# Multi-head graph attention with online softmax over rounds of gathered neighbours

A Trainium2 kernel in raw Bass, and a series of changes to it. Each change is traced through the code, then its result is given.

`prepare` projects the node features into `kv_rows` and `node_rows`, sorts the edge keys, orders the nodes and leaves the tables that the rounds read. Each round takes up to `C` neighbours per node: VectorE and TensorE plan `step_tab`, then every step handles `G` neighbours for the 128 nodes of one tile. In a step GpSimd gathers rows into one of `U` slots of `kv`, the sync queue loads `q`, VectorE forms scores, running maxima and weighted values, ScalarE computes indices, exponentials and the last neighbour's weighted values, and TensorE adds the neighbours into `sum_ps`. VectorE rescales `acc` by the change of maximum and adds `sum_ps`, with `s`, `pv` and `sum_ps` double-buffered. Counting semaphores such as `prod_made`, `exp_made`, `acc_scaled` and `acc_added`, raised once per step, order the engines and also VectorE against itself.

## The inputs

The reference program's inputs, by name, type and shape:

~~~text
x: float32 [12500, 256]
src: int32 [200000]
dst: int32 [200000]
L0_gnn_Wq: float32 [256, 256]
L0_gnn_bq: float32 [256]
L0_gnn_Wk: float32 [256, 256]
L0_gnn_bk: float32 [256]
L0_gnn_Wv: float32 [256, 256]
L0_gnn_bv: float32 [256]
L0_gnn_Wo: float32 [256, 256]
L0_gnn_bo: float32 [256]
~~~

## The kernel

This version passes the check below. Parts that the changes do not touch are left out, as marked.

~~~python
from contextlib import ExitStack
import concourse.bass as bass
from concourse import mybir
P = 128
N, D, E = 12500, 256, 200000
HEADS = 8
HD = D // HEADS
TILES = (N + P - 1) // P
NP = TILES * P
QW = D + 1
VW = HEADS * (HD + 1)
KVW = D + VW
PW = 3 * D
BW = PW + D
R = 4
EP = 125
EF = E // EP
FBITS, PBITS = 11, 7
SF = 1 << FBITS
HALF, QUARTER = SF // 2, SF // 4
SLOTS = P * SF
ROW_SHIFT = 14
COL_MASK = (1 << ROW_SHIFT) - 1
KEY_BASE = 0x20000000
SENTINEL = KEY_BASE | (COL_MASK << ROW_SHIFT)
CH = 320
CHUNKS = EF // CH
POOL_HOTS = 28
CLIP = 1022
G = 3
QR = 2 * R
BP = 65
C = 39
TAB = TILES + 1
U = 6
V = G - 1
B = 6
STEPS = C // G + (E // P + (TILES - 1) * (G - 1)) // G
LOOPS = (STEPS - 2) // B
assert B % 2 == 0 and B % U == 0
NEG = -3.0e30
M0 = -1.0e30
SCALE = HD ** -0.5
EPS = 1e-5
RUNG = 14
assert TILES % RUNG == 0 and C % G == 0 and EF % CH == 0
F32, I32, BF16 = mybir.dt.float32, mybir.dt.int32, mybir.dt.bfloat16
ALU = mybir.AluOpType
ACT = mybir.ActivationFunctionType
AX = mybir.AxisListType
def prepare(nc, sem, x_rows, xT, src, dst, wT, bias, woT, kv_rows, node_rows, edge_keys, q_perm,
            ident, ones, upper, bias_parts, ones_b, wo_sb, node_id, start_f, tile_deg, gmax_i):
    with ExitStack() as ps:
        def sb(name, shape, dtype=F32):
            return ps.enter_context(nc.sbuf_tensor(name, shape, dtype))
        def pp(name, shape, dtype=F32):
            return ps.enter_context(nc.psum_tensor(name, shape, dtype))
        A = [sb("sort_a", [P, SF]), sb("sort_b", [P, SF])]
        src_sb = sb("src_sb", [EP, EF], I32)
        dst_sb = A[1][0:EP, 0:EF].bitcast(I32)
        hi_b, lo_b = sb("hi_b", [EP, EF], BF16), sb("lo_b", [EP, EF], BF16)
        hot_hi, hot_lo = sb("hot_hi", [EP, TILES, CH], BF16), sb("hot_lo", [EP, P, CH], BF16)
        digit = hot_hi[:, 0:2 * EF // CH, :].rearrange("p v e -> p (v e)").bitcast(I32)
        early_f = hot_lo[0:BP, :, :].rearrange("p v e -> p (v e)")
        bias_f, part = early_f[:, 0:2 * BW].bitcast(F32), early_f[:, 2 * BW:3 * BW]
        w_sb = sb("w_sb", [P, 2, PW])
        xt_sb = sb("xt_sb", [P, R, 2, P])
        kv_st, q_st = sb("kv_st", [P, R, KVW]), sb("q_st", [P, R, D])
        qg = kv_st[:, :, :].rearrange("p r w -> p (r w)").rearrange("p (r w) -> p r w", r=QR)
        pid, gray, sgn_i = sb("pid", [P, 1], I32), sb("gray", [P, 1], I32), sb("sgn_i", [P, 9], I32)
        sgn = sb("sgn", [P, 9])
        O = [sb("ord_a", [P, P]), sb("ord_b", [P, P])]
        nid_f, deg, excl = sb("nid_f", [P, P]), sb("deg", [P, P]), sb("excl", [P, P])
        start_i, ord_i = sb("start_i", [P, P], I32), sb("ord_i", [P, P], I32)
        row_sum, row_max, row_off, gmax_f = (sb(x, [P, 1]) for x in ("row_sum", "row_max", "row_off", "gmax_f"))
        hist_ps, misc_ps = pp("hist_ps", [P, 512]), pp("misc_ps", [P, 512])
        kv_ps = [pp("kv_ps0", [P, 512]), pp("kv_ps1", [P, 512])]
        q_ps = [pp("q_ps0", [P, 512]), pp("q_ps1", [P, 512])]
        T_ps = [pp("T_ps0", [P, QUARTER]), pp("T_ps1", [P, QUARTER])]
        src_in, dst_in, w_in, bias_in, wo_in, consts, digits = (
            sem(x) for x in ("src_in", "dst_in", "w_in", "bias_in", "wo_in", "consts", "digits"))
        hots_made, pool_hots_made, hot_used = sem("hots_made"), sem("pool_hots_made"), sem("hot_used")
        sort_done = sem("sort_done")
# ... lines 84 to 91 left out
        SPAN = range(FBITS + 1, FBITS + PBITS + 1)
        HOT_AT = {1: 0, 5: 1, 7: 2, 8: 3, 9: 4}
        ORDER_AT = 10
        BODIES = TILES // R
        EARLY, MIDDLE = [3, 3, 2, 2, 0], 4
        AFTER_TURN = {1: 1, 3: 1, 5: 1, 9: 1}
        AFTER_PHASE = {13: 1, 14: 1, 15: 2, 16: 2}
# ... lines 99 to 102 left out
        with nc.Block() as block:
# ... lines 104 to 107 left out
                def did(ins, who="edges"):
                    n[0] += 1
                    mine[who] = n[0]
                    ins.then_inc(sort_done, 1)
                def settle(who="edges"):
                    dve.wait_ge(sort_done, mine[who])
                def stage(bufs, c, lo, width, bit):
                    a, b = (bufs[x][:, lo:lo + width].rearrange("p (m two j) -> p m two j", two=2, j=1 << bit) for x in (c, 1 - c))
                    settle()
                    did(dve.tensor_tensor(b[:, :, 0, :], a[:, :, 0, :], a[:, :, 1, :], ALU.min))
                    beside()
                    did(dve.tensor_tensor(b[:, :, 1, :], a[:, :, 0, :], a[:, :, 1, :], ALU.max))
                    beside()
                    return 1 - c
                def flip(t, by=-1.0):
                    settle()
                    did(dve.tensor_scalar(t, t, by, None, ALU.mult))
                def flip_after(t, width, k):
                    w = (width - 1).bit_length()
                    if k < w - 1:
                        flip(t[:, 0:width].rearrange("p (m w) -> p m w", w=4 << k)[:, :, 1 << k:3 << k])
                    elif k == w - 1:
                        flip(t[:, 0:width // 2], sgn[:, 7:8])
                        flip(t[:, width // 2:width], sgn[:, 8:9])
                def hot_chunk(c):
                    if c:
                        dve.wait_ge(hot_used, c)
                    for v in range(P):
                        dve.tensor_scalar(hot_lo[:, v, :], lo_b[:, c * CH:(c + 1) * CH], float(v), None, ALU.is_equal)
                    for v in range(POOL_HOTS, TILES):
                        last = dve.tensor_scalar(hot_hi[:, v, :], hi_b[:, c * CH:(c + 1) * CH], float(v), None, ALU.is_equal)
                    last.then_inc(hots_made, 1)
# ... lines 140 to 185 left out
                    def did_(ins):
                        did(ins, "nodes")
                    def settle_():
                        settle("nodes")
# ... lines 190 to 281 left out
                def beside():
                    if begun[0]:
                        next(ordering, None)
# ... lines 285 to 341 left out
                def load_x(t, j):
                    sp.dma_start(xt_sb[:, j, :, :], xT[:, :, bass.ds(t * P, P)]).then_inc(xt_in[j], 16)
                def store_rows(t, j):
                    sp.wait_ge(kv_staged, t + 1)
                    sp.dma_start(kv_rows[bass.ds(t * P, P), :], kv_st[:, j, :]).then_inc(kv_out[j], 16)
                    sp.dma_start(node_rows[bass.ds(t * P, P), 0:D], q_st[:, j, :]).then_inc(q_out[j], 16)
# ... lines 348 to 362 left out
                def store_q(t, j, turn):
                    sp.wait_ge(qg_in[j], 16 * turn + 16)
                    sp.dma_start(q_perm[bass.ds(t * P, P), :], qg[:, j, 0:D]).then_inc(qg_out[j], 16)
# ... lines 366 to 381 left out
            def _(pool):
# ... lines 383 to 405 left out
                def take_starts(u):
                    most = min(R, TILES - u)
                    for t in range(u, u + most):
                        pool.wait_ge(qg_in[t % QR], 16 * (t // QR) + 16)
                    pool.tensor_copy(start_f[:, u:u + most].unsqueeze(2), qg[:, u % QR:u % QR + most, D:QW].bitcast(I32)).then_inc(start_taken, 1)
                for t in range(TILES):
# ... lines 412 to 414 left out
                    pool.indirect_dma_start(out=qg[:, t % QR, 0:QW], out_offset=None, in_=node_rows,
                                            in_offset=bass.IndirectOffsetOnAxis(ap=node_id[:, t:t + 1], axis=0),
                                            bounds_check=NP - 1, oob_is_err=False).then_inc(qg_in[t % QR], 16)
                    if t >= QR - 1 and t % R == R - 1:
                        take_starts(t - QR + 1)
                for u in range(TILES // R * R - R, TILES, R):
                    take_starts(u)
            @block.tensor
            def _(pe):
                def count_chunk(c):
                    pe.wait_ge(hots_made, c + 1)
                    pe.wait_ge(pool_hots_made, c + 1)
                    for e in range(CH):
                        last = pe.matmul(hist_ps[0:TILES, 0:P], hot_hi[:, :, e], hot_lo[:, :, e],
                                         start=c == 0 and e == 0, stop=c == CHUNKS - 1 and e == CH - 1)
                    last.then_inc(hot_used, 1)
                def project(t, j, turn, first=False):
                    pe.wait_ge(xt_in[j], 16 * turn + 16)
                    if not first:
                        pe.wait_ge(kv_staged, t - 1)
                    for ps, a, b in ((kv_ps[j % 2], 0, 2 * D), (q_ps[j % 2], 2 * D, PW)):
                        for kc in range(2):
                            pe.matmul(ps[:, 0:b - a], xt_sb[:, j, kc, :], w_sb[:, kc, a:b], start=kc == 0, stop=False)
                        last = pe.matmul(ps[:, 0:b - a], ones_b[:, :], bias_parts[:, a:b], start=False, stop=True)
                    last.then_inc(kv_made, 1)
                def project_bodies(a, b):
                    if a == 0:
                        for j in range(R):
                            project(j, j, 0, first=j < 2)
                    if b > max(a, 1):
                        with pe.Fori(max(a, 1), b) as i:
                            for j in range(R):
                                project(i * R + j, j, i)
# ... lines 448 to 460 left out
                def turn_quarter(k, way, r):
                    count = 8 * (k - SPAN[0]) + 4 * (way == "back") + r
                    pe.wait_ge(sort_done, at[k, way, r // 2])
                    if count >= 2:
                        pe.wait_ge(unturned, count - 1)
                    a = A[halves[k - SPAN[0]][way == "back"][0]]
                    for b in range(QUARTER // P):
                        last = pe.transpose(T_ps[r % 2][:, b * P:(b + 1) * P],
                                            a[:, r * QUARTER + b * P:r * QUARTER + (b + 1) * P], ident[:, :])
                    last.then_inc(turned, 1)
# ... lines 471 to 482 left out
            def _(act):
                def stage_rows(t, j, turn, first=False):
                    act.wait_ge(kv_made, t + 1)
                    if not first:
                        act.wait_ge(kv_out[j], 16 * turn)
                        act.wait_ge(q_out[j], 16 * turn)
                    act.activation(kv_st[:, j, 0:D], kv_ps[j % 2][:, 0:D], ACT.Copy)
                    act.activation(kv_st[:, j, D:KVW].rearrange("p (g w) -> p g w", w=HD + 1)[:, :, 0:HD],
                                   kv_ps[j % 2][:, D:2 * D].rearrange("p (g w) -> p g w", w=HD), ACT.Copy)
                    act.activation(q_st[:, j, :], q_ps[j % 2][:, 0:D], ACT.Copy, scale=SCALE).then_inc(kv_staged, 1)
                def stage_bodies(a, b):
                    if a == 0:
                        for j in range(R):
                            stage_rows(j, j, 0, first=True)
                    if b > max(a, 1):
                        with act.Fori(max(a, 1), b) as i:
                            for j in range(R):
                                stage_rows(i * R + j, j, i)
                act.wait_ge(sort_done, at["ones"])
                stage_bodies(0, sum(EARLY) + MIDDLE)
                def unturn_quarter(k, way, r):
                    act.wait_ge(turned, 8 * (k - SPAN[0]) + 4 * (way == "back") + r + 1)
                    b = A[halves[k - SPAN[0]][way == "back"][1]]
                    act.activation(b[:, r * QUARTER:(r + 1) * QUARTER], T_ps[r % 2][:, :], ACT.Copy).then_inc(unturned, 1)
# ... lines 507 to 514 left out
def bounded(eng, value, most):
    return eng.snap(value).with_bounds(min_val=0, max_val=most)
def gnn_kernel(nc, x_rows, xT, src, dst, wT, bias, woT, out):
    with ExitStack() as ctx:
        def sb(name, shape, dtype=F32):
            return ctx.enter_context(nc.sbuf_tensor(name, shape, dtype))
        def sem(name):
            return ctx.enter_context(nc.semaphore(name))
        kv_rows = nc.dram_tensor("kv_rows", (NP, KVW), F32).ap()
        node_rows = nc.dram_tensor("node_rows", (NP, QW), F32).ap()
        edge_keys = nc.dram_tensor("edge_keys", (SLOTS, 1), I32).ap()
        q_perm = nc.dram_tensor("q_perm", (TAB * P, D), F32).ap()
# ... lines 527 to 534 left out
                ident, ones, upper, bias_parts, ones_b, wo_sb, node_id, start_f, tile_deg, gmax_i)
        acc = sb("acc", [P, TAB * VW])
        runmax = sb("runmax", [P, TAB * HEADS])
        cols, mask = sb("cols", [P, TAB, C], I32), sb("mask", [P, TAB, C])
        step_tab = sb("step_tab", [1, STEPS + 1], I32)
        round_base = sb("round_base", [P, 1])
        acc_zeroed = sem("acc_zeroed")
        CUTS = TAB * VW * 3 // 10, TAB * VW * 6 // 10
        with nc.Block() as block:
            @block.vector
            def _(dve):
                dve.memset(acc[:, 0:CUTS[0]], 0.0)
                dve.memset(runmax[:, :], M0)
                dve.memset(round_base[:, :], 0.0)
                dve.memset(mask[:, TILES, :], NEG)
                dve.memset(cols[:, TILES, :], 0).then_inc(acc_zeroed, 1)
            @block.gpsimd
            def _(pool):
                pool.memset(acc[:, CUTS[0]:CUTS[1]], 0.0).then_inc(acc_zeroed, 1)
            @block.scalar
            def _(act):
                act.activation(acc[:, CUTS[1]:], ones[:, 0:1].to_broadcast([P, TAB * VW - CUTS[1]]), ACT.Copy,
                               scale=0.0).then_inc(acc_zeroed, 1)
        gmax = nc.values_load(gmax_i[0:1, 0:1], min_val=1, max_val=E)
        with nc.Fori(0, (gmax + (C - 1)) // C):
            one_round(nc, sem, kv_rows, edge_keys, q_perm, ident, ones, upper, node_id, start_f, tile_deg,
                      acc, runmax, cols, mask, step_tab, round_base)
        finish(nc, sem, out, x_rows, ident, bias_parts, ones_b, wo_sb, node_id, acc)
def one_round(nc, new_sem, kv_rows, edge_keys, q_perm, ident, ones, upper, node_id, start_f, tile_deg,
              acc, runmax, cols, mask, step_tab, round_base):
    used = []
    def sem(name):
        used.append(new_sem(name))
        return used[-1]
    with ExitStack() as ps:
        def sb(name, shape, dtype=F32):
            return ps.enter_context(nc.sbuf_tensor(name, shape, dtype))
        def pp(name, shape, dtype=F32):
            return ps.enter_context(nc.psum_tensor(name, shape, dtype))
        run_at = sb("run_at", [P, TILES], I32)
        rows = sb("rows", [P, RUNG, C], I32)
        rem, nsteps, ends = sb("rem", [P, 1]), sb("nsteps", [P, 1]), sb("ends", [P, 1])
        thresh = sb("thresh", [P, C // G])
        tile_tab = sb("tile_tab", [1, STEPS], I32)
        idx = sb("idx", [P, U, G], I32)
        kv = sb("kv", [P, U, G, KVW])
        q = sb("q", [P, U, D])
        prod = sb("prod", [P, G, D])
        s = sb("s", [P, 2, (G + 1) * HEADS])
        pv = sb("pv", [P, 2, G * VW])
        room = pv[:, :, :].rearrange("p b w -> p (b w)")
        step_f, past, tile_f = room[:, 0:STEPS], room[:, STEPS:2 * STEPS], kv[0:1, U - 1, :, :].rearrange("p g w -> p (g w)")[:, 0:STEPS]
        place_f = prod[0:1, :, :].rearrange("p g d -> p (g d)")[:, 0:STEPS]
        tab_ps = [pp("tab_ps0", [1, 512]), pp("tab_ps1", [1, 512]), pp("tab_ps2", [1, 512]), pp("tab_ps3", [1, 512])]
        end_ps = pp("end_ps", [P, 512])
        sum_ps = [pp("sum_ps0", [P, 512]), pp("sum_ps1", [P, 512])]
        plan = sem("plan")
        iotas, ends_made, counts_made, tab_ready = sem("iotas"), sem("ends_made"), sem("counts_made"), sem("tab_ready")
        runs_in = [sem(f"runs_in{i}") for i in range(TILES // RUNG)]
        run_at_ready, runs_ready = sem("run_at_ready"), sem("runs_ready")
        idx_ready, kv_in, q_in = sem("idx_ready"), [sem(f"kv_in{j}") for j in range(U)], [sem(f"q_in{j}") for j in range(U)]
        prod_made, scored, old_copied, masked, max_made, diffs_made = (
            sem(x) for x in ("prod_made", "scored", "old_copied", "masked", "max_made", "diffs_made"))
        exp_made, pv_made, last_made, acc_scaled, summed, acc_added = (
            sem(x) for x in ("exp_made", "pv_made", "last_made", "acc_scaled", "summed", "acc_added"))
        CUT = 512
        pieces = [(a, min(a + CUT, STEPS)) for a in range(0, STEPS, CUT)]
        at = {}
        with nc.Block() as block:
            @block.vector
            def _(dve):
                n = [0]
                def did(ins):
                    n[0] += 1
                    ins.then_inc(plan, 1)
                def settle():
                    dve.wait_ge(plan, n[0])
                did(dve.tensor_scalar(rem[:, :], round_base[:, :], -1.0, None, ALU.mult))
                dve.tensor_scalar(run_at[:, :], start_f[:, :], round_base[:, :], float(SLOTS - C), ALU.add, ALU.min).then_inc(run_at_ready, 1)
                settle()
                did(dve.tensor_scalar(rem[:, :], tile_deg[:, :], rem[:, :], float(C), ALU.add, ALU.min))
                dve.wait_ge(iotas, 2)
                settle()
                did(dve.tensor_scalar(thresh[:, :], thresh[:, :], rem[:, :], None, ALU.is_lt))
                settle()
                did(dve.tensor_reduce(nsteps[:, :], thresh[:, :], AX.X, ALU.add))
                at["nsteps"] = n[0]
                dve.wait_ge(ends_made, 1)
                did(dve.tensor_copy(ends[:, :], end_ps[:, 0:1]))
                settle()
                did(dve.tensor_scalar(past, step_f, ends[:, :], None, ALU.is_ge))
                at["past"] = n[0]
                dve.wait_ge(counts_made, 1)
                for j, (a, b) in enumerate(pieces):
                    did(dve.tensor_copy(tile_f[:, a:b], tab_ps[2 * j][:, 0:b - a]))
                    did(dve.tensor_tensor(place_f[:, a:b], step_f[0:1, a:b], tab_ps[2 * j + 1][:, 0:b - a], ALU.subtract))
                settle()
                did(dve.tensor_copy(tile_tab[:, :], tile_f))
                did(dve.tensor_scalar(place_f, place_f, float(G), float(C - G), ALU.mult, ALU.min))
                settle()
                did(dve.scalar_tensor_tensor(place_f, tile_f, float(C), place_f, ALU.mult, ALU.add))
                settle()
                did(dve.scalar_tensor_tensor(place_f, place_f, float(P), tile_f, ALU.mult, ALU.add))
                settle()
                did(dve.memset(step_tab[:, STEPS:], TILES))
                settle()
                dve.tensor_copy(step_tab[:, 0:STEPS], place_f).then_inc(tab_ready, 1)
                for r in range(TILES // RUNG):
                    dve.wait_ge(runs_in[r], 16 * RUNG)
                    part = cols[:, r * RUNG:(r + 1) * RUNG, :]
                    mpart = mask[:, r * RUNG:(r + 1) * RUNG, :]
                    did(dve.tensor_scalar(rows[:, :, :], part, ROW_SHIFT, COL_MASK, ALU.logical_shift_right, ALU.bitwise_and))
                    did(dve.tensor_scalar(part, part, COL_MASK, None, ALU.bitwise_and))
                    settle()
                    did(dve.tensor_tensor(mpart, rows[:, :, :],
                                          node_id[:, r * RUNG:(r + 1) * RUNG].unsqueeze(2).to_broadcast([P, RUNG, C]), ALU.not_equal))
                    settle()
                    did(dve.tensor_scalar(mpart, mpart, NEG, None, ALU.mult))
                settle()
                dve.tensor_scalar(round_base[:, :], round_base[:, :], float(C), None, ALU.add).then_inc(runs_ready, 1)
                mflat = mask[:, :, :].rearrange("p t c -> p (t c)")
                def score(k, j, turn):
                    dve.wait_ge(kv_in[j], 16 * G * turn + 16 * G)
                    dve.wait_ge(q_in[j], 16 * turn + 16)
                    dve.tensor_tensor(prod[:, :, :], kv[:, j, :, 0:D], q[:, j, :].unsqueeze(1).to_broadcast([P, G, D]),
                                      ALU.mult).then_inc(prod_made, 1)
                def score_sum(k, b, peeled=False):
                    dve.wait_ge(prod_made, k + 1)
                    if not peeled:
                        dve.wait_ge(last_made, k - 1)
                    dve.tensor_reduce(s[:, b, 0:G * HEADS], prod[:, :, :].rearrange("p g (h d) -> p (g h) d", d=HD),
                                      AX.X, ALU.add).then_inc(scored, 1)
                def mask_scores(k, b, col, tile):
                    dve.tensor_copy(s[:, b, G * HEADS:], runmax[:, bass.ds(tile * HEADS, HEADS)]).then_inc(old_copied, 1)
                    dve.wait_ge(scored, k + 1)
                    sv = s[:, b, 0:G * HEADS].rearrange("p (g h) -> p g h", h=HEADS)
                    dve.tensor_tensor(sv, sv, mflat[:, bass.ds(col, G)].unsqueeze(2).to_broadcast([P, G, HEADS]), ALU.add).then_inc(masked, 1)
                def maxima(k, b, tile):
                    m = runmax[:, bass.ds(tile * HEADS, HEADS)]
                    dve.wait_ge(tab_ready, 1)
                    dve.wait_ge(old_copied, k + 1)
                    dve.wait_ge(masked, k + 1)
                    dve.tensor_reduce(m, s[:, b, :].rearrange("p (g h) -> p h g", h=HEADS), AX.X, ALU.max).then_inc(max_made, 1)
                def differences(k, b, tile):
                    m = runmax[:, bass.ds(tile * HEADS, HEADS)]
                    dve.wait_ge(max_made, k + 1)
                    sa = s[:, b, :].rearrange("p (g h) -> p g h", h=HEADS)
                    dve.tensor_tensor(sa, sa, m.unsqueeze(1).to_broadcast([P, G + 1, HEADS]), ALU.subtract).then_inc(diffs_made, 1)
                def weigh(k, j, b, peeled=False):
                    dve.wait_ge(exp_made, k + 1)
                    if not peeled:
                        dve.wait_ge(summed, k - 1)
                    dve.tensor_tensor(pv[:, b, 0:V * VW].rearrange("p (g h w) -> p g h w", g=V, w=HD + 1),
                                      kv[:, j, 0:V, D:KVW].rearrange("p g (h w) -> p g h w", w=HD + 1),
                                      s[:, b, 0:V * HEADS].rearrange("p (g h) -> p g h", h=HEADS).unsqueeze(3).to_broadcast([P, V, HEADS, HD + 1]),
                                      ALU.mult).then_inc(pv_made, 1)
                def scale_acc(k, b, tile, first=False):
                    if not first:
                        dve.wait_ge(acc_added, k)
                    dve.wait_ge(exp_made, k + 1)
                    at_tile = acc[:, bass.ds(tile * VW, VW)].rearrange("p (h w) -> p h w", w=HD + 1)
                    dve.tensor_tensor(at_tile, at_tile,
                                      s[:, b, G * HEADS:].unsqueeze(2).to_broadcast([P, HEADS, HD + 1]), ALU.mult).then_inc(acc_scaled, 1)
                def add_sum(k, b, tile):
                    dve.wait_ge(acc_scaled, k + 1)
                    dve.wait_ge(summed, k + 1)
                    at_tile = acc[:, bass.ds(tile * VW, VW)]
                    dve.tensor_tensor(at_tile, at_tile, sum_ps[b][:, 0:VW], ALU.add).then_inc(acc_added, 1)
                dve.wait_ge(tab_ready, 1)
                dve.wait_ge(runs_ready, 1)
                tile_r = [dve.alloc_register(f"tile_{b}") for b in range(3)]
                col_r = [dve.alloc_register(f"col_{b}") for b in range(3)]
                def look_up(k, c):
                    v = dve.value_load(step_tab[0:1, bass.ds(k, 1)], min_val=0, max_val=TAB * C * P - 1)
                    dve.reg_mov(tile_r[c], v & (P - 1))
                    dve.reg_mov(col_r[c], v >> PBITS)
                def step(k, j, turn, peel=False, last=False):
                    b, b1 = j % 2, (j + 1) % 2
                    score_sum(k + 1, b1, peeled=peel and j == 0)
                    weigh(k, j % U, b, peeled=peel and j < 2)
                    tile, tile1, col1 = (bounded(dve, tile_r[j % 3], TILES), bounded(dve, tile_r[(j + 1) % 3], TILES),
                                         bounded(dve, col_r[(j + 1) % 3], TAB * C - G))
                    before = None if peel and j == 0 else bounded(dve, tile_r[(j + 2) % 3], TILES)
                    look_up(k + 2, (j + 2) % 3)
                    mask_scores(k + 1, b1, col1, tile1)
                    maxima(k + 1, b1, tile1)
                    if before is not None:
                        add_sum(k - 1, b1, before)
                    if not last:
                        score(k + 2, (j + 2) % U, turn + (j + 2) // U)
                    scale_acc(k, b, tile, first=peel and j == 0)
                    differences(k + 1, b1, tile1)
                look_up(0, 0)
                look_up(1, 1)
                score(0, 0, 0)
                score_sum(0, 0, peeled=True)
                tile, col = bounded(dve, tile_r[0], TILES), bounded(dve, col_r[0], TAB * C - G)
                mask_scores(0, 0, col, tile)
                maxima(0, 0, tile)
                score(1, 1, 0)
                differences(0, 0, tile)
                for j in range(B):
                    step(j, j, 0, peel=True)
                with dve.Fori(1, LOOPS) as kk:
                    for j in range(B):
                        step(kk * B + j, j, kk * (B // U))
                for k in range(LOOPS * B, STEPS - 1):
                    step(k, k - LOOPS * B, LOOPS * (B // U), last=k == STEPS - 2)
                k = STEPS - 1
                weigh(k, k % U, k % 2)
                tile, before = bounded(dve, tile_r[k % 3], TILES), bounded(dve, tile_r[(k - 1) % 3], TILES)
                add_sum(k - 1, (k - 1) % 2, before)
                scale_acc(k, k % 2, tile)
                add_sum(k, k % 2, tile)
                for r in tile_r + col_r:
                    dve.free_register(r)
            @block.gpsimd
            def _(pool):
                pool.iota(thresh[:, :], pattern=[[G, C // G]], base=0, channel_multiplier=0,
                          allow_small_or_imprecise_dtypes=True).then_inc(iotas, 1)
                pool.iota(step_f, pattern=[[1, STEPS]], base=0, channel_multiplier=0,
                          allow_small_or_imprecise_dtypes=True).then_inc(iotas, 1)
                pool.wait_ge(run_at_ready, 1)
                for i in range(TILES):
                    pool.indirect_dma_start(out=cols[:, i, :], out_offset=None, in_=edge_keys,
                                            in_offset=bass.IndirectOffsetOnAxis(ap=run_at[:, i:i + 1], axis=0),
                                            bounds_check=SLOTS - 1, oob_is_err=False).then_inc(runs_in[i // RUNG], 16)
                freed = pool.alloc_register("freed")
                pool.reg_mov(freed, 1)
                def ready(k, first=False):
                    pool.wait_ge(idx_ready, k + 1)
                    if not first:
                        pool.wait_ge(pv_made, freed)
                        pool.wait_ge(last_made, freed)
                        pool.reg_add(freed, freed, 1)
                def gather(k, j, first=False, last=False):
                    for g in range(G):
                        if g == G - 1 and not last:
                            ready(k + 1, first=first)
                        pool.indirect_dma_start(out=kv[:, j, g, :], out_offset=None, in_=kv_rows,
                                                in_offset=bass.IndirectOffsetOnAxis(ap=idx[:, j, g:g + 1], axis=0),
                                                bounds_check=NP - 1, oob_is_err=False).then_inc(kv_in[j], 16)
                ready(0, first=True)
                for j in range(B):
                    gather(j, j % U, first=j + 1 < U)
                with pool.Fori(1, LOOPS) as kk:
                    for j in range(B):
                        gather(kk * B + j, j % U)
                for k in range(LOOPS * B, STEPS):
                    gather(k, k % U, last=k == STEPS - 1)
                pool.free_register(freed)
            @block.sync
            def _(sp):
                def load_q(k, j, first=False):
                    tile = sp.value_load(tile_tab[0:1, bass.ds(k, 1)], min_val=0, max_val=TILES)
                    if not first:
                        sp.wait_ge(prod_made, k - U + 1)
                    sp.dma_start(q[:, j, :], q_perm[bass.ds(tile * P, P), :]).then_inc(q_in[j], 16)
                sp.wait_ge(tab_ready, 1)
                for j in range(B):
                    load_q(j, j % U, first=j < U)
                with sp.Fori(1, LOOPS) as kk:
                    for j in range(B):
                        load_q(kk * B + j, j % U)
                for k in range(LOOPS * B, STEPS):
                    load_q(k, k % U)
            @block.scalar
            def _(act):
                cflat = cols[:, :, :].rearrange("p t c -> p (t c)")
                def indices(k, j, turn):
                    v = act.value_load(step_tab[0:1, bass.ds(k, 1)], min_val=0, max_val=TAB * C * P - 1)
                    col = bounded(act, v >> PBITS, TAB * C - G)
                    if not isinstance(turn, int) or turn:
                        act.wait_ge(kv_in[j], 16 * G * turn)
                    act.activation(idx[:, j, :], cflat[:, bass.ds(col, G)], ACT.Copy).then_inc(idx_ready, 1)
                def weights(k, b):
                    act.wait_ge(diffs_made, k + 1)
                    act.activation(s[:, b, :], s[:, b, :], ACT.Exp).then_inc(exp_made, 1)
                def weigh_last(k, j, turn, b, peeled=False):
                    act.wait_ge(exp_made, k + 1)
                    act.wait_ge(kv_in[j], 16 * G * turn + 16 * G)
                    if not peeled:
                        act.wait_ge(summed, k - 1)
                    for h in range(HEADS):
                        at_h = h * (HD + 1)
                        last = act.activation(pv[:, b, V * VW + at_h:V * VW + at_h + HD + 1], kv[:, j, V, D + at_h:D + at_h + HD + 1],
                                              ACT.Copy, scale=s[:, b, V * HEADS + h:V * HEADS + h + 1])
                    last.then_inc(last_made, 1)
# ... lines 823 to 826 left out
                weights(0, 0)
                weigh_last(0, 0, 0, 0, peeled=True)
                for k in range(B):
                    indices(k + U, k % U, 1)
                    weights(k + 1, (k + 1) % 2)
                    weigh_last(k + 1, (k + 1) % U, (k + 1) // U, (k + 1) % 2, peeled=k == 0)
                with act.Fori(1, LOOPS - 1) as kk:
                    for j in range(B):
# ... lines 835 to 837 left out
                        weigh_last(k + 1, (j + 1) % U, kk * (B // U) + (j + 1) // U, (j + 1) % 2)
                for k in range((LOOPS - 1) * B, STEPS - 1):
                    if k + U < STEPS:
                        indices(k + U, k % U, (k + U) // U)
                    weights(k + 1, (k + 1) % 2)
                    weigh_last(k + 1, (k + 1) % U, (k + 1) // U, (k + 1) % 2)
            @block.tensor
            def _(pe):
                pe.wait_ge(plan, at["nsteps"])
                pe.matmul(end_ps[:, 0:1], upper[:, :], nsteps[:, :], start=True, stop=False)
                pe.matmul(end_ps[:, 0:1], ident[:, :], nsteps[:, :], start=False, stop=True).then_inc(ends_made, 1)
                pe.wait_ge(plan, at["past"])
                for j, (a, b) in enumerate(pieces):
                    pe.matmul(tab_ps[2 * j][:, 0:b - a], ones[0:TILES, 0:1], past[0:TILES, a:b], start=True, stop=True)
                    last = pe.matmul(tab_ps[2 * j + 1][:, 0:b - a], nsteps[0:TILES, :], past[0:TILES, a:b], start=True, stop=True)
                last.then_inc(counts_made, 1)
                def total(k, b, peeled=False):
                    pe.wait_ge(pv_made, k + 1)
                    if not peeled:
                        pe.wait_ge(acc_added, k - 1)
                    for g in range(V):
                        pe.matmul(sum_ps[b][:, 0:VW], ident[:, :], pv[:, b, g * VW:(g + 1) * VW], start=g == 0, stop=False)
                    pe.wait_ge(last_made, k + 1)
                    pe.matmul(sum_ps[b][:, 0:VW], ident[:, :], pv[:, b, V * VW:G * VW], start=False, stop=True).then_inc(summed, 1)
                for j in range(B):
                    total(j, j % 2, peeled=j < 2)
                with pe.Fori(1, LOOPS) as kk:
                    for j in range(B):
                        total(kk * B + j, j % 2)
                for k in range(LOOPS * B, STEPS):
                    total(k, k % 2)
        with nc.Block() as block:
            @block.gpsimd
            def _(pool):
                numbers = range(used[0].num, used[-1].num + 1)
                assert len(numbers) == len(used)
                pool.dma_reset(numbers)
                pool.sem_clear(numbers)
def finish(nc, sem, out, x_rows, ident, bias_parts, ones_b, wo_sb, node_id, acc):
    with ExitStack() as ps:
        def sb(name, shape, dtype=F32):
            return ps.enter_context(nc.sbuf_tensor(name, shape, dtype))
        def pp(name, shape, dtype=F32):
            return ps.enter_context(nc.psum_tensor(name, shape, dtype))
# ... lines 882 to 894 left out
        with nc.Block() as block:
            @block.vector
            def _(dve):
                def at_tile(t, h, pair):
                    inside = not isinstance(t, int)
                    h1 = 1 - h
                    def of(tile):
                        return acc[:, bass.ds(tile * VW, VW)].rearrange("p (g w) -> p g w", w=HD + 1)
                    if inside or 0 <= t + 2 < TILES:
                        dve.wait_ge(zmax, t + 3)
# ... lines 905 to 944 left out
            def _(pe):
                def turn(t, h):
                    pe.wait_ge(o_made, t + 1)
                    for kc in range(2):
                        last = pe.transpose(oT_ps[h][:, kc * P:(kc + 1) * P], o[:, h, kc * P:(kc + 1) * P], ident[:, :])
                    last.then_inc(oT_made, 1)
                def project(t, h, first=False):
                    pe.wait_ge(oT_staged, t + 1)
                    if not first:
                        pe.wait_ge(y_made, t - 1)
                    for kc in range(2):
                        pe.matmul(y_ps[h][:, 0:D], oT[:, h, kc * P:(kc + 1) * P], wo_sb[:, kc, :], start=kc == 0, stop=False)
                    pe.matmul(y_ps[h][:, 0:D], ones_b[:, :], bias_parts[:, PW:BW], start=False, stop=True).then_inc(proj_made, 1)
                turn(0, 0)
                turn(1, 1)
                for h in range(2):
                    project(h, h, first=True)
                    turn(2 + h, h)
                with pe.Fori(1, TILES // 2 - 1) as i:
# ... lines 964 to 969 left out
            def _(act):
                def deviation(t, h):
                    act.wait_ge(mv_made, t + 1)
                    act.activation(rstd[:, h, :], mv[:, h, 1:2], ACT.Sqrt, bias=eps_sb[:, :]).then_inc(std_made, 1)
                act.wait_ge(eps_set, 1)
                with act.Fori(0, TILES // 2) as i:
                    for h in range(2):
                        deviation(2 * i + h, h)
# ... lines 978 to 993 left out
def kernel(x, src, dst, L0_gnn_Wq, L0_gnn_bq, L0_gnn_Wk, L0_gnn_bk, L0_gnn_Wv, L0_gnn_bv, L0_gnn_Wo, L0_gnn_bo):
# ... lines 995 to 998 left out
    def contraction_first(w):
        return np.ascontiguousarray(np.asarray(w).reshape(2, P, -1).transpose(1, 0, 2))
# ... lines 1001 to 1014 left out
    args = [nc.dram_tensor(f"in_{name}", a.shape, mybir.dt.from_np(a.dtype), kind="ExternalInput").ap() for name, a in arrays.items()]
    out = nc.dram_tensor("out_rows", (N, D), F32, kind="ExternalOutput").ap()
# ... lines 1017 to 1020 left out
~~~

## The check

Each version is built for the chip and then run in the instruction-level simulator with its race detector on. The run must end, and the outputs must be finite and agree with the reference within bounds. A version can fail by a data race (a PSUM bank conflict among them), a semaphore race, a deadlock, NaN or inf, wrong values, a read of memory that it has not written, or a refusal by the build. The simulator fills memory that was never written with NaN and refuses most reads of bytes that still belong to an earlier tile.

## Change 1, to the kernel above

~~~diff
--- before.py
+++ after.py
@@ -27,10 +27,10 @@
 CHUNKS = EF // CH
 POOL_HOTS = 28
 CLIP = 1022
-G = 3
+G = 2
 QR = 2 * R
 BP = 65
-C = 39
+C = 40
 TAB = TILES + 1
 U = 6
 V = G - 1
@@ -582,9 +582,9 @@
         prod = sb("prod", [P, G, D])
         s = sb("s", [P, 2, (G + 1) * HEADS])
         pv = sb("pv", [P, 2, G * VW])
-        room = pv[:, :, :].rearrange("p b w -> p (b w)")
-        step_f, past, tile_f = room[:, 0:STEPS], room[:, STEPS:2 * STEPS], kv[0:1, U - 1, :, :].rearrange("p g w -> p (g w)")[:, 0:STEPS]
-        place_f = prod[0:1, :, :].rearrange("p g d -> p (g d)")[:, 0:STEPS]
+        room = kv[:, :, :, :].rearrange("p u g w -> p (u g w)")
+        step_f, past = room[:, 0:STEPS], room[:, STEPS:2 * STEPS]
+        tile_f, place_f = room[0:1, 2 * STEPS:3 * STEPS], room[0:1, 3 * STEPS:4 * STEPS]
         tab_ps = [pp("tab_ps0", [1, 512]), pp("tab_ps1", [1, 512]), pp("tab_ps2", [1, 512]), pp("tab_ps3", [1, 512])]
         end_ps = pp("end_ps", [P, 512])
         sum_ps = [pp("sum_ps0", [P, 512]), pp("sum_ps1", [P, 512])]
@@ -664,8 +664,9 @@
                         dve.wait_ge(last_made, k - 1)
                     dve.tensor_reduce(s[:, b, 0:G * HEADS], prod[:, :, :].rearrange("p g (h d) -> p (g h) d", d=HD),
                                       AX.X, ALU.add).then_inc(scored, 1)
-                def mask_scores(k, b, col, tile):
+                def old_maximum(k, b, tile):
                     dve.tensor_copy(s[:, b, G * HEADS:], runmax[:, bass.ds(tile * HEADS, HEADS)]).then_inc(old_copied, 1)
+                def mask_scores(k, b, col):
                     dve.wait_ge(scored, k + 1)
                     sv = s[:, b, 0:G * HEADS].rearrange("p (g h) -> p g h", h=HEADS)
                     dve.tensor_tensor(sv, sv, mflat[:, bass.ds(col, G)].unsqueeze(2).to_broadcast([P, G, HEADS]), ALU.add).then_inc(masked, 1)
@@ -710,16 +711,19 @@
                     dve.reg_mov(col_r[c], v >> PBITS)
                 def step(k, j, turn, peel=False, last=False):
                     b, b1 = j % 2, (j + 1) % 2
-                    score_sum(k + 1, b1, peeled=peel and j == 0)
-                    weigh(k, j % U, b, peeled=peel and j < 2)
                     tile, tile1, col1 = (bounded(dve, tile_r[j % 3], TILES), bounded(dve, tile_r[(j + 1) % 3], TILES),
                                          bounded(dve, col_r[(j + 1) % 3], TAB * C - G))
                     before = None if peel and j == 0 else bounded(dve, tile_r[(j + 2) % 3], TILES)
                     look_up(k + 2, (j + 2) % 3)
-                    mask_scores(k + 1, b1, col1, tile1)
-                    maxima(k + 1, b1, tile1)
+                    score_sum(k + 1, b1, peeled=peel and j == 0)
                     if before is not None:
                         add_sum(k - 1, b1, before)
+                    old_maximum(k + 1, b1, tile1)
+                    weigh(k, j % U, b, peeled=peel and j < 2)
+                    mask_scores(k + 1, b1, col1)
+                    if before is not None:
+                        add_sum(k - 1, b1, before)
+                    maxima(k + 1, b1, tile1)
                     if not last:
                         score(k + 2, (j + 2) % U, turn + (j + 2) // U)
                     scale_acc(k, b, tile, first=peel and j == 0)
@@ -729,7 +733,8 @@
                 score(0, 0, 0)
                 score_sum(0, 0, peeled=True)
                 tile, col = bounded(dve, tile_r[0], TILES), bounded(dve, col_r[0], TAB * C - G)
-                mask_scores(0, 0, col, tile)
+                old_maximum(0, 0, tile)
+                mask_scores(0, 0, col)
                 maxima(0, 0, tile)
                 score(1, 1, 0)
                 differences(0, 0, tile)
~~~

The change sets G to 2 and C to 40, moves the planning scratch into kv, splits out old_maximum, and calls add_sum both before old_maximum and before maxima. Two things are to be checked: whether each step's sum_ps enters acc exactly once with acc_added advancing by one, and whether the scratch in kv is last read before the gathers write there.

`add_sum` waits for `acc_scaled` k + 1 and `summed` k + 1, adds `sum_ps[b]` to `acc` in place and raises `acc_added`. In step 0 `before` is `None`. In step 1 both calls are `add_sum(k - 1, b1, before)` with k - 1 = 0 and `b1` = 0. The first waits for `acc_scaled` 1 and `summed` 1. The second waits for the same two counts, which are already reached.

Between them stand `old_maximum`, which waits for nothing, `weigh`, whose `exp_made` 2 follows `differences` of step 0, and `mask_scores`, whose `scored` 3 is raised by the `score_sum` issued before the first `add_sum`. None of these waits names `acc_added`. The second call reads `acc` while the first call's write to the same columns is unordered: a data race. From step 1 on the sum is also added twice and `acc_added` rises by two per step, against the one that `scale_acc` and `total` assume.

The scratch is in order: 4 * 849 = 3396 columns fit in 6 * 2 * 520 = 6240, and gathers stand behind `idx_ready`, which `indices` raises after reading `step_tab`.

Verdict: it fails with a data race.

Result: the version failed with a data race.

~~~text
RaceCondition: Single-core race (core 0)
READ(acc) without proper synchronization with prior op WRITE(acc) which is DVE instruction #1915, but this READ is only synchronized with DVE instructions through #1914.
Prior Instruction I-6785 : DVE TensorTensor out=[dt.float32@acc_set:R[DVE_tmp_6790][[26136, 128], [1, 264]]] in=[dt.float32@acc_set:R[DVE_tmp_6790][[26136, 128], [1, 264]], dt.float32@sum_ps0_set:[[512, 128], [1, 264]]] op=AluOpType.add  update:S[acc_added]++1
Current Instruction I-6809 : DVE TensorTensor wait:S[summed]>=1 out=[dt.float32@acc_set:R[DVE_tmp_6790][[26136, 128], [1, 264]]] in=[dt.float32@acc_set:R[DVE_tmp_6790][[26136, 128], [1, 264]], dt.float32@sum_ps0_set:[[512, 128], [1, 264]]] op=AluOpType.add  update:S[acc_added]++1
~~~

## Change 2, to the kernel above

~~~diff
--- before.py
+++ after.py
@@ -582,9 +582,9 @@
         prod = sb("prod", [P, G, D])
         s = sb("s", [P, 2, (G + 1) * HEADS])
         pv = sb("pv", [P, 2, G * VW])
-        room = pv[:, :, :].rearrange("p b w -> p (b w)")
-        step_f, past, tile_f = room[:, 0:STEPS], room[:, STEPS:2 * STEPS], kv[0:1, U - 1, :, :].rearrange("p g w -> p (g w)")[:, 0:STEPS]
-        place_f = prod[0:1, :, :].rearrange("p g d -> p (g d)")[:, 0:STEPS]
+        room = kv[:, :, :, :].rearrange("p u g w -> p (u g w)")
+        step_f, past = room[:, 0:STEPS], room[:, STEPS:2 * STEPS]
+        tile_f, place_f = room[0:1, 2 * STEPS:3 * STEPS], room[0:1, 3 * STEPS:4 * STEPS]
         tab_ps = [pp("tab_ps0", [1, 512]), pp("tab_ps1", [1, 512]), pp("tab_ps2", [1, 512]), pp("tab_ps3", [1, 512])]
         end_ps = pp("end_ps", [P, 512])
         sum_ps = [pp("sum_ps0", [P, 512]), pp("sum_ps1", [P, 512])]
~~~

The change moves step_f, past, tile_f and place_f from pv, kv slot U - 1 and prod into consecutive ranges at the start of kv. Two things are to be checked: whether the last planning read of these ranges is ordered before the first gather into the kv slots they cover, and whether the four ranges are disjoint and fit within kv.

`past` is read by TensorE, whose last planning matmul raises `counts_made`; `dve.wait_ge(counts_made, 1)` precedes the copies into `tile_f`. `step_f`, `tile_f` and `place_f` are read by VectorE instructions counted with `did`, all but the last, and each `settle()` waits for every earlier count of `plan`. The last read is `dve.tensor_copy(step_tab[:, 0:STEPS], place_f)`, which raises `tab_ready`.

`gather(0, 0)` stands behind `ready(0, first=True)`, which waits for `idx_ready` 1. In the printed code only `indices` raises it, after taking its column from `step_tab`. That table read is untouched, and the printed kernel, free of races, has it behind the table's writer. Every planning read is thus complete before the first gather writes a slot.

`STEPS` is 13 + 1756 // 3 = 598. The ranges are columns 0 to 598, 598 to 1196, 1196 to 1794 and 1794 to 2392, disjoint by their bounds. A `kv` row has 6 * 3 * 520 = 9360 columns, so they lie in slots 0 and 1. The `iota` fills all of `step_f`, the comparison all of `past`, and the pieces (0, 512) and (512, 598) all of the other two.

Verdict: it passes the check.

Result: the version passed the check.

## Change 3, on top of change 2

~~~diff
--- before.py
+++ after.py
@@ -27,10 +27,10 @@
 CHUNKS = EF // CH
 POOL_HOTS = 28
 CLIP = 1022
-G = 3
+G = 2
 QR = 2 * R
 BP = 65
-C = 39
+C = 40
 TAB = TILES + 1
 U = 6
 V = G - 1
@@ -664,8 +664,9 @@
                         dve.wait_ge(last_made, k - 1)
                     dve.tensor_reduce(s[:, b, 0:G * HEADS], prod[:, :, :].rearrange("p g (h d) -> p (g h) d", d=HD),
                                       AX.X, ALU.add).then_inc(scored, 1)
-                def mask_scores(k, b, col, tile):
+                def old_maximum(k, b, tile):
                     dve.tensor_copy(s[:, b, G * HEADS:], runmax[:, bass.ds(tile * HEADS, HEADS)]).then_inc(old_copied, 1)
+                def mask_scores(k, b, col):
                     dve.wait_ge(scored, k + 1)
                     sv = s[:, b, 0:G * HEADS].rearrange("p (g h) -> p g h", h=HEADS)
                     dve.tensor_tensor(sv, sv, mflat[:, bass.ds(col, G)].unsqueeze(2).to_broadcast([P, G, HEADS]), ALU.add).then_inc(masked, 1)
@@ -710,16 +711,18 @@
                     dve.reg_mov(col_r[c], v >> PBITS)
                 def step(k, j, turn, peel=False, last=False):
                     b, b1 = j % 2, (j + 1) % 2
-                    score_sum(k + 1, b1, peeled=peel and j == 0)
-                    weigh(k, j % U, b, peeled=peel and j < 2)
                     tile, tile1, col1 = (bounded(dve, tile_r[j % 3], TILES), bounded(dve, tile_r[(j + 1) % 3], TILES),
                                          bounded(dve, col_r[(j + 1) % 3], TAB * C - G))
                     before = None if peel and j == 0 else bounded(dve, tile_r[(j + 2) % 3], TILES)
                     look_up(k + 2, (j + 2) % 3)
-                    mask_scores(k + 1, b1, col1, tile1)
-                    maxima(k + 1, b1, tile1)
+                    score_sum(k + 1, b1, peeled=peel and j == 0)
                     if before is not None:
                         add_sum(k - 1, b1, before)
+                    old_maximum(k + 1, b1, tile1)
+                    weigh(k, j % U, b, peeled=peel and j < 2)
+                    mask_scores(k + 1, b1, col1)
+                    scale_acc(k, b, tile, first=peel and j == 0)
+                    maxima(k + 1, b1, tile1)
                     if not last:
                         score(k + 2, (j + 2) % U, turn + (j + 2) // U)
                     scale_acc(k, b, tile, first=peel and j == 0)
@@ -729,7 +732,8 @@
                 score(0, 0, 0)
                 score_sum(0, 0, peeled=True)
                 tile, col = bounded(dve, tile_r[0], TILES), bounded(dve, col_r[0], TAB * C - G)
-                mask_scores(0, 0, col, tile)
+                old_maximum(0, 0, tile)
+                mask_scores(0, 0, col)
                 maxima(0, 0, tile)
                 score(1, 1, 0)
                 differences(0, 0, tile)
~~~

The change sets G to 2 and C to 40, splits old_maximum from mask_scores, moves add_sum before old_maximum, and calls scale_acc before maxima as well as after score. Two things are to be checked: whether acc is multiplied by each step's factor in s exactly once with acc_scaled advancing by one, and whether the planning scratch in kv holds four ranges of the new STEPS.

`scale_acc` multiplies one tile of `acc` in place by `s[:, b, G * HEADS:]` and raises `acc_scaled`. Each `step` now calls it twice with the same `k`, `b` and `tile`. In step 0 both calls have `first=True`, so neither waits for `acc_added`; each waits only for `exp_made` 1, reached already when the first call starts.

Between the two, `maxima(1, ...)` waits for `tab_ready` 1, `old_copied` 2 and `masked` 2, all raised by instructions issued before the first call. `score(2, ...)` waits for `kv_in[2]` and `q_in[2]`, which are DMA counts. Nothing waits for `acc_scaled` 1 before the second call reads `acc`. That read is unordered against the first call's write to the same columns: a data race.

A second fault lies behind it, since later steps scale the accumulated sums by the square of the factor and `acc_scaled` rises by two per step. The race is met first, in step 0 of the first round. The scratch is sound: `STEPS` is 20 + 829 = 849, and 4 * 849 = 3396 columns fit in 6 * 2 * 520 = 6240.

Verdict: it fails with a data race.

Result: the version failed with a data race.

~~~text
RaceCondition: Single-core race (core 0)
READ(acc) without proper synchronization with prior op WRITE(acc) which is DVE instruction #1910, but this READ is only synchronized with DVE instructions through #1909.
Prior Instruction I-6741 : DVE TensorTensor out=[dt.float32@acc_set:R[DVE_tmp_6746][[26136, 128], [1, 264]]] in=[dt.float32@acc_set:R[DVE_tmp_6746][[26136, 128], [1, 264]], dt.float32@s_set+16:[[48, 128], [1, 8], [0, 33]]] op=AluOpType.mult  update:S[acc_scaled]++1
Current Instruction I-6756 : DVE TensorTensor wait:S[exp_made]>=1 out=[dt.float32@acc_set:R[DVE_tmp_6746][[26136, 128], [1, 264]]] in=[dt.float32@acc_set:R[DVE_tmp_6746][[26136, 128], [1, 264]], dt.float32@s_set+16:[[48, 128], [1, 8], [0, 33]]] op=AluOpType.mult  update:S[acc_scaled]++1
~~~

## Change 4, on top of change 2

~~~diff
--- before.py
+++ after.py
@@ -27,10 +27,10 @@
 CHUNKS = EF // CH
 POOL_HOTS = 28
 CLIP = 1022
-G = 3
+G = 2
 QR = 2 * R
 BP = 65
-C = 39
+C = 40
 TAB = TILES + 1
 U = 6
 V = G - 1
@@ -664,8 +664,9 @@
                         dve.wait_ge(last_made, k - 1)
                     dve.tensor_reduce(s[:, b, 0:G * HEADS], prod[:, :, :].rearrange("p g (h d) -> p (g h) d", d=HD),
                                       AX.X, ALU.add).then_inc(scored, 1)
-                def mask_scores(k, b, col, tile):
+                def old_maximum(k, b, tile):
                     dve.tensor_copy(s[:, b, G * HEADS:], runmax[:, bass.ds(tile * HEADS, HEADS)]).then_inc(old_copied, 1)
+                def mask_scores(k, b, col):
                     dve.wait_ge(scored, k + 1)
                     sv = s[:, b, 0:G * HEADS].rearrange("p (g h) -> p g h", h=HEADS)
                     dve.tensor_tensor(sv, sv, mflat[:, bass.ds(col, G)].unsqueeze(2).to_broadcast([P, G, HEADS]), ALU.add).then_inc(masked, 1)
@@ -716,10 +717,13 @@
                                          bounded(dve, col_r[(j + 1) % 3], TAB * C - G))
                     before = None if peel and j == 0 else bounded(dve, tile_r[(j + 2) % 3], TILES)
                     look_up(k + 2, (j + 2) % 3)
-                    mask_scores(k + 1, b1, col1, tile1)
-                    maxima(k + 1, b1, tile1)
+                    score_sum(k + 1, b1, peeled=peel and j == 0)
+                    old_maximum(k + 1, b1, tile1)
+                    weigh(k, j % U, b, peeled=peel and j < 2)
+                    mask_scores(k + 1, b1, col1)
                     if before is not None:
                         add_sum(k - 1, b1, before)
+                    maxima(k + 1, b1, tile1)
                     if not last:
                         score(k + 2, (j + 2) % U, turn + (j + 2) // U)
                     scale_acc(k, b, tile, first=peel and j == 0)
@@ -729,7 +733,8 @@
                 score(0, 0, 0)
                 score_sum(0, 0, peeled=True)
                 tile, col = bounded(dve, tile_r[0], TILES), bounded(dve, col_r[0], TAB * C - G)
-                mask_scores(0, 0, col, tile)
+                old_maximum(0, 0, tile)
+                mask_scores(0, 0, col)
                 maxima(0, 0, tile)
                 score(1, 1, 0)
                 differences(0, 0, tile)
~~~

The change sets G to 2 and C to 40, splits old_maximum from mask_scores, and adds score_sum and weigh calls after look_up beside those at the top of step. Two things are to be checked: whether scored and pv_made advance by exactly one per step, as their waiters assume, and whether s[:, b1] receives its sums and old maximum only after its earlier readers finish.

The two calls at the top of `step`, `score_sum(k + 1, b1, ...)` and `weigh(k, j % U, b, ...)`, remain, and the same two stand again after `look_up`. `scored` is 1 after `score_sum(0, 0, peeled=True)` and 3 after step 0, while `mask_scores` of step 0 waits for 2, the top call's count. `pv_made` is 2 after step 0, so `total(1, ...)` meets its count of 2 before `weigh(1, ...)` has written `pv[:, 1]`. Neither count advances by one.

In step 0 `b1` is 1, and `s[:, 1]` has no earlier reader. The top `score_sum` waits for `prod_made` 2 and writes `s[:, 1, 0:G * HEADS]`. `weigh(0, ...)` waits for `exp_made` 1, which follows `differences(0, ...)`, issued before that write. The repeated `score_sum` waits for `prod_made` 2 again; with `peeled` true it skips `last_made`. Nothing waits for `scored` 2 in between, so the two writes to the same bytes are unordered: a data race.

It is met ahead of the `pv_made` fault, since this is step 0's first repeated instruction. The early `pv_made` would harm a chip too.

Verdict: it fails with a data race.

Result: the version failed with a data race.

~~~text
RaceCondition: Single-core race (core 0)
WRITE(s) without proper synchronization with prior op WRITE(s) which is DVE instruction #1906, but this WRITE is only synchronized with DVE instructions through #1905.
Prior Instruction I-6703 : DVE TensorReduce wait:S[prod_made]>=2 out=[dt.float32@s_set+24:[[48, 128], [1, 16]]] in=[dt.float32@prod_set:[[512, 128], [32, 16], [1, 32]]] op=AluOpType.add axis=AxisListType.X  update:S[scored]++1
Current Instruction I-6728 : DVE TensorReduce wait:S[prod_made]>=2 out=[dt.float32@s_set+24:[[48, 128], [1, 16]]] in=[dt.float32@prod_set:[[512, 128], [32, 16], [1, 32]]] op=AluOpType.add axis=AxisListType.X  update:S[scored]++1
~~~
